# A change to a kernel

A Trainium2 kernel in raw Bass. Each change is traced through the code before it is run; then its result is given, and at the end why.

## The inputs

From the reference program:

~~~python
kernel_name = 'mk_seq_preln_d1_jaxref_r4_6f2c23'
~~~

The reference program's inputs, by name, type and shape:

~~~text
L0_attn_x: float32 [2, 2048, 256]
L0_attn_Wq: float32 [256, 256]
L0_attn_bq: float32 [256]
L0_attn_Wk: float32 [256, 256]
L0_attn_bk: float32 [256]
L0_attn_Wv: float32 [256, 256]
L0_attn_bv: float32 [256]
L0_attn_Wo: float32 [256, 256]
L0_attn_bo: float32 [256]
L0_ffn_gate_w: float32 [8, 256]
L0_ffn_up_w: float32 [8, 256, 256]
L0_ffn_up_b: float32 [8, 256]
L0_ffn_down_w: float32 [8, 256, 256]
L0_ffn_down_b: float32 [8, 256]
L0_ffn_sh_up_w: float32 [256, 256]
L0_ffn_sh_up_b: float32 [256]
L0_ffn_sh_down_w: float32 [256, 256]
L0_ffn_sh_down_b: float32 [256]
~~~

## The kernel

This version passes the check below. Parts that the changes do not touch are left out, as marked.

~~~python
from contextlib import ExitStack
import concourse.bass as bass
from concourse import mybir
P = 128
ALU = mybir.AluOpType
ACT = mybir.ActivationFunctionType
AX_X = mybir.AxisListType.X
F32 = mybir.dt.float32
F32R = mybir.dt.float32r
B, T, D = 2, 2048, 256
H, DH = 16, 16
NE = 8
HID = 256
TOK = 512
CH = TOK // P
NT = B * T // TOK
TPB = T // TOK
KC = D // P
HG = 4
NG = H // HG
HH = H // KC
SLOT = 32
VW = DH + 1
EPS_LN = 1e-5
EPS_DEN = 1e-6
GAP = [
    [("CORE", 0), ("AV", 0)],
    [("CORE", 1), ("U", 0), ("AV", 1)],
    [("CORE", 2), ("T", 0), ("AV", 2)],
    [("CORE", 3), ("U", 1), ("OT", 0), ("AV", 3)],
    [("CORE", 4), ("T", 1), ("OP", 0), ("AV", 4)],
    [("CORE", 5), ("U", 2), ("OT", 1), ("AV", 5)],
    [("CORE", 6), ("T", 2), ("OP", 1), ("AV", 6)],
    [("CORE", 7), ("OT", 2), ("X2T", 0), ("AV", 7)],
    [("U", 3), ("T", 3), ("OP", 2)],
    [("X2T", 1), ("OT", 3)],
    [("X2T", 2), ("OP", 3)],
    [("LN1", 0), ("LN1", 1)],
    [("Q", 0), ("X2T", 3)],
    [("LG", 0), ("Q", 1)],
    [("LGT", 0), ("K", 0)],
    [("K", 1), ("REXP", 0), ("EXP", 0), ("EXP", 1)],
    [("MAP", 0), ("MAP", 1), ("V", 0)],
    [("V", 1)],
    [("KT", 0)],
    [("KT", 1)],
]
GAPS = len(GAP)
FRONT = ("LN1", "Q", "K", "EXP", "MAP", "V", "KT")
FRONT_ORDER = [p for products in GAP for p in products if p[0] in FRONT]
NO_BANK = ("AV", "LG", "LGT", "EXP", "REXP", "MAP")
STATS_AT = 8
BEFORE_LN1 = 9
MAP_AT = 16
ROUTE_AT = 16
def assign_banks():
    bank_of, place, count, last = {}, {}, [0, 0], 1
    for products in GAP:
        for name, k in products:
            if name in NO_BANK:
                continue
            for product in ([("A", 2 * k), ("A", 2 * k + 1)] if name == "CORE" else [(name, k)]):
                last = k % 2 if product in FRONT_ORDER else 1 - last
                bank_of[product] = last
                place[product] = count[last]
                count[last] += 1
    return bank_of, place, count
BANK, PLACE, PER_STEP = assign_banks()
FRONT_BANKED = [p for p in FRONT_ORDER if p[0] not in NO_BANK]
FIRST = {p: [q for q in FRONT_BANKED if BANK[q] == BANK[p]].index(p) for p in FRONT_BANKED}
FIRST_FRONT = [("LN1", 0), ("LN1", 1), ("Q", 0), ("Q", 1), ("EXP", 0), ("MAP", 0), ("K", 0), ("K", 1), ("EXP", 1),
               ("MAP", 1), ("V", 0), ("V", 1), ("KT", 0), ("KT", 1)]
assert [p for p in FIRST_FRONT if p[0] not in NO_BANK] == FRONT_BANKED
FIRST_COUNT = [len([q for q in FRONT_BANKED if BANK[q] == b]) for b in range(2)]
ATT_MATS = ("q", "k", "v", "o")
NUM_STAGE = 2
NUM_ATT = len(ATT_MATS) + 1
OB_PER_TILE = CH + 1
ROUTER_STEPS = 23
def build(nc, x, w_att, w_up, w_down, w_gate, b_qk, b_vo, b_up, b_down, ident_in, causal_in, rank_in, out):
    with ExitStack() as ctx:
        def sb(name, shape, dtype=F32):
            return ctx.enter_context(nc.sbuf_tensor(name, shape, dtype))
        def sem(name):
            return ctx.enter_context(nc.semaphore(name))
        att_hi = [sb(f"w{m}_hi", [P, KC, D], F32R) for m in ATT_MATS]
        att_lo = [sb(f"w{m}_lo", [P, KC, D], F32R) for m in ATT_MATS]
        up_hi = sb("up_hi", [P, NE + 1, KC, HID], F32R)
        up_lo = sb("up_lo", [P, NE + 1, KC, HID], F32R)
        down_hi = sb("down_hi", [P, NE + 1, KC, D], F32R)
        down_lo = sb("down_lo", [P, NE + 1, KC, D], F32R)
        gate_hi = sb("gate_hi", [P, KC, P], F32R)
        gate_lo = sb("gate_lo", [P, KC, P], F32R)
        bdown_hi = sb("bdown_hi", [P, D], F32R)
        bdown_lo = sb("bdown_lo", [P, D], F32R)
        stages = sb("stages", [P, NUM_STAGE, KC * D])
        stage = [stages[:, i, :] for i in range(NUM_STAGE)]
# ... lines 98 to 108 left out
        xn = xn_q[:, :].rearrange("p (c d) -> p c d", c=CH)
        q_map = xn_q[:, :].rearrange("p (k n) -> p k n", k=KC)
        xT_hi = sb("xT_hi", [P, KC, TOK], F32R)
        xT_lo = sb("xT_lo", [P, KC, TOK], F32R)
        q_diag = sb("q_diag", [P, 2, H, P])
        k_map = sb("k_map", [P, KC, TOK])[:, :, :]
        k_tok = sb("k_tok", [P, CH, D])
        v_slot = sb("v_slot", [P, CH, H, SLOT])
        work = sb("work", [P, 2, TOK])
        above = {"Q": k_tok[:, :, :].rearrange("p (k j) d -> p k (j d)", k=KC), "K": work[:, :, :]}
        state = sb("state", [P, 2, KC, HH * SLOT])
        carry = sb("carry", [P, 2, H, VW])
# ... lines 121 to 140 left out
        shares = sb("shares", [P, CH, NE])
        comb = sb("comb", [P, CH, SLOT])
        combT = sb("combT", [P, TOK], F32R)
        h = stages[:, :, :].rearrange("p i (k n) -> p (i k) n", n=TOK)
        assert NUM_STAGE * KC * D == KC * TOK
        h_hi = [sb(f"h_hi{i}", [P, KC, TOK], F32R) for i in range(2)]
        h_lo = sb("h_lo", [P, KC, TOK], F32R)
        ab = [ctx.enter_context(nc.psum_tensor(f"ab{i}", [P, TOK], F32)) for i in range(2)]
        ob = ctx.enter_context(nc.psum_tensor("ob", [P, TOK], F32))
        cb = ctx.enter_context(nc.psum_tensor("cb", [P, TOK], F32))
        zb = [ctx.enter_context(nc.psum_tensor(f"zb{i}", [P, TOK], F32)) for i in range(KC)]
        yb = [ctx.enter_context(nc.psum_tensor(f"yb{i}", [P, TOK], F32)) for i in range(KC)]
# ... lines 153 to 157 left out
        zeroed = sem("zeroed")
# ... lines 159 to 169 left out
        below_ready, exp_ready = sem("below_ready"), sem("exp_ready")
        queries_mapped, keys_mapped = sem("queries_mapped"), sem("keys_mapped")
        q_spread = [sem(f"q_spread{i}") for i in range(2)]
        state_ready = sem("state_ready")
        group_done = sem("group_done")
# ... lines 175 to 183 left out
        h_hi_ready, h_lo_ready = sem("h_hi_ready"), sem("h_lo_ready")
        h_half_used = sem("h_half_used")
        y_full = sem("y_full")
        y_taken = sem("y_taken")
        shares_ready = sem("shares_ready")
        out_stored = sem("out_stored")
        def f32(ap):
            return ap.bitcast(F32)
        primed = {id(s): n for s, n in ((y_taken, 2), (h_ready, 2), (h_lo_ready, 2), (h_half_used, 1), (y_full, 1), (combT_ready, 1),
                                         (cb_full, 1), (out_stored, 16))}
        def after(s, signals):
            if isinstance(signals, int):
                signals = max(signals, 0)
            return signals + primed.get(id(s), 0)
        def part_from_wait(eng):
            eng.nop(nofuse=True)
        def bank(product):
            return ab[BANK[product]]
        def before(product, t):
            b = BANK[product]
            if product not in FRONT_ORDER:
                left_out = 0
                if isinstance(t, int) and t == NT - 1:
                    left_out = len([q for q in FRONT_BANKED if BANK[q] == b and PLACE[q] < PLACE[product]])
                return FIRST_COUNT[b] + PER_STEP[b] * t + PLACE[product] - left_out
            if isinstance(t, int) and t <= 0:
                return FIRST[product] if t == 0 else -1
            return FIRST_COUNT[b] + PER_STEP[b] * (t - 1) + PLACE[product]
        def at_free(product, t):
            n = before(product, t)
            return max(n, 0) if isinstance(n, int) else n
        def at_full(product, t):
            if isinstance(t, int) and t < 0:
                return 0
            return before(product, t) + 1
        def other_bank(product, earlier):
            return BANK[product] != BANK[earlier]
        def full_sem(product):
            return ab_full[BANK[product]]
        def free_sem(product):
            return ab_free[BANK[product]]
# ... lines 225 to 231 left out
        def stage_index(n):
            return n if n < NUM_ATT else (n - NUM_ATT) % NUM_STAGE
        def staged(n):
            width = mats[n][2].shape[2]
            i = stage_index(n)
            if i < NUM_STAGE:
                flat = stage[i]
            else:
                flat = x2[:, 0, :, :].rearrange("p c d -> p (c d)")[:, KC * D * (i - NUM_STAGE):KC * D * (i - NUM_STAGE + 1)] \
                    if i < NUM_STAGE + 2 else x2[:, 1, 0:KC, :].rearrange("p c d -> p (c d)")
            return flat[:, 0:KC * width].rearrange("p (k n) -> p k n", k=KC)
        def loads_of_stage(n):
            return len([m for m in range(n + 1) if stage_index(m) == stage_index(n)])
        def mats_of_gap(g):
            per = -(-(len(mats) - NUM_ATT) // (GAPS - 2))
            first = NUM_ATT + per * g
            return range(min(first, len(mats)), min(first + per, len(mats)))
        block = ctx.enter_context(nc.Block())
        @block.sync
        def _(sp):
# ... lines 252 to 255 left out
            def load_mat(n):
                if n >= NUM_ATT:
                    last = max(m for m in range(n) if stage_index(m) == stage_index(n))
                    sp.wait_ge(mat_lo, last + 1)
                    sp.wait_ge(mat_hi, last + 1)
                sp.dma_start(staged(n), mats[n][2]).then_inc(stage_loaded[stage_index(n)], 16)
            def load_x(t):
                sp.dma_start(x_in[:, t % 2, :, :], x_rows[t]).then_inc(x_loaded, 16)
            def spread_q(t, c):
                if c == 0:
                    sp.wait_ge(queries_mapped, t + 1)
                    sp.wait_ge(zeroed, after(zeroed, 1))
                sp.wait_ge(group_done, after(group_done, NG * CH * t + NG * (c - 1)))
                for i in range(HH):
                    sp.dma_start(q_diag[DH * i:DH * (i + 1), c % 2, :, :].rearrange(
                        "p (k i) n -> p i k n", k=KC)[:, i, :, :],
                        q_map[DH * i:DH * (i + 1), :, P * c:P * (c + 1)]).then_inc(q_spread[c % 2], 16)
            def step(t_core, t_front, t_exp):
                spread_q(t_core, 2)
                spread_q(t_core, 3)
                if t_front is not None:
                    if not (isinstance(t_front, int) and t_front + 1 >= NT):
                        sp.wait_ge(free_sem(("OP", CH - 1)), at_full(("OP", CH - 1), t_core))
                        load_x(t_front + 1)
                    spread_q(t_front, 0)
                    spread_q(t_front, 1)
                if t_exp is not None:
                    store(t_exp)
            def store(t):
                sp.wait_ge(y_taken, after(y_taken, 2 * (NE + 1) * (t + 1)))
                sp.dma_start(out_rows[t], x2[:, t % 2, :, :]).then_inc(out_stored, 16)
            sp.sem_inc(y_taken, 2)
# ... lines 288 to 300 left out
            for dst, src in consts:
                sp.dma_start(dst, src).then_inc(const_loaded, 16)
            for n in range(3, NUM_ATT):
                load_mat(n)
# ... lines 305 to 308 left out
            for g in range(GAPS):
# ... lines 310 to 318 left out
                if g == 17:
                    spread_q(1, 0)
                    spread_q(1, 1)
            with sp.Fori(1, NT - 2) as t:
                step(t, t + 1, t - 1)
            step(NT - 2, NT - 1, NT - 3)
            step(NT - 1, None, NT - 2)
            store(NT - 1)
            sp.wait_ge(out_stored, after(out_stored, 16 * NT))
        @block.gpsimd
        def _(pool):
            def input_rstd(t):
                pool.wait_ge(ln1_var, t + 1)
                pool.tensor_tensor(rstd1[:, :], var1[:, :], minus_half[:, :], ALU.pow).then_inc(ln1_rstd, 1)
            pool.memset(minus_half[:, :], -0.5).then_inc(half_set, 1)
            pool.memset(carry[:, :, :, :], 0.0)
            pool.memset(comb[:, :, :], 0.0)
            pool.memset(v_slot[:, :, :, :], 0.0).then_inc(slots_zeroed, 1)
            pool.wait_ge(half_set, 1)
            input_rstd(0)
            pool.memset(q_diag[:, :, :, :], 0.0)
            pool.memset(state[:, :, :, :], 0.0)
            pool.memset(f32(combT[:, :]), 0.0).then_inc(zeroed, 1)
            pool.wait_ge(zeroed, 1)
            def split_lo(n):
                pool.wait_ge(mat_hi, n + 1)
                pool.tensor_tensor(mats[n][1], staged(n), f32(mats[n][0]), ALU.subtract).then_inc(mat_lo, 1)
            def bias_input(t):
                pool.wait_ge(xn_ready, t + 1)
                pool.tensor_tensor(x_in[:, t % 2, :, :], x_in[:, t % 2, :, :],
                                   bvo[:, 1:2, :].to_broadcast([P, CH, D]), ALU.add).then_inc(x_biased, 1)
            def map_keys(t):
                pool.wait_ge(exp_ready, 2 * (t + 1))
                pool.tensor_tensor(k_map, k_map, above["K"], ALU.add).then_inc(keys_mapped, 1)
            def step(t_core, t_front, t_exp):
                for g in range(GAPS):
                    for name, c in GAP[g]:
                        if name == "OP" and t_core is not None:
                            pool.wait_ge(ln2_var, CH * t_core + c + 1)
                            pool.tensor_tensor(rstd[:, c:c + 1], var[:, c:c + 1], minus_half[:, c:c + 1],
                                               ALU.pow).then_inc(ln2_rstd, 1)
                    if g == STATS_AT and t_front is not None:
                        input_rstd(t_front)
                    if g == BEFORE_LN1 + 1 and t_front is not None:
                        bias_input(t_front)
                    if g == MAP_AT and t_front is not None:
                        map_keys(t_front)
                    if t_exp is None:
                        for n in mats_of_gap(g):
                            split_lo(n)
            map_keys(0)
            pool.wait_ge(const_loaded, 16 * 5)
            bias_input(0)
            pool.wait_ge(mat_lo, NUM_ATT)
            step(0, 1, None)
            with pool.Fori(1, NT - 1) as t:
                step(t, t + 1, t - 1)
            step(NT - 1, None, NT - 2)
        @block.tensor
        def _(pe):
            def split_product(dst, w_hi, w_lo, x_hi, x_lo, first, last):
                pe.matmul(dst, w_hi, x_hi, start=first, stop=False)
                pe.matmul(dst, w_hi, x_lo, start=False, stop=False)
                return pe.matmul(dst, w_lo, x_hi, start=False, stop=last)
            def project(name, k, t):
                m = ATT_MATS.index(name.lower())
                pe.wait_ge(free_sem((name, k)), at_free((name, k), t))
                for kc in range(KC):
                    last = split_product(bank((name, k))[:, :], att_hi[m][:, kc, P * k:P * (k + 1)],
                                         att_lo[m][:, kc, P * k:P * (k + 1)], xT_hi[:, kc, :], xT_lo[:, kc, :],
                                         kc == 0, kc == KC - 1)
                last.then_inc(full_sem((name, k)), 1)
            def core(c, half, t):
                groups = (2 * half, 2 * half + 1)
                if half == 0:
                    if c % 2 == 0:
                        pe.wait_ge(q_spread[0], 16 * HH * (2 * t + c // 2 + 1))
                    else:
                        pe.wait_ge(q_spread[1], 16 * HH * (2 * t + c // 2 + 1))
                    pe.wait_ge(keys_mapped, t + 1)
                for g in groups:
                    k = g * HG // HH
                    pe.wait_ge(free_sem(("A", NG * c + g)), at_free(("A", NG * c + g), t))
                    pe.matmul(bank(("A", NG * c + g))[:, :], k_map[:, k, P * c:P * (c + 1)],
                              q_diag[:, c % 2, HG * g:HG * (g + 1), :], start=True, stop=True)\
                        .then_inc(full_sem(("A", NG * c + g)), 1)
                if half == 0:
                    pe.wait_ge(ob_free, after(ob_free, OB_PER_TILE * t + c))
                    if c == 0:
                        pe.wait_ge(router, after(router, ROUTER_STEPS * t))
                        pe.wait_ge(state_ready, t + 1)
                    else:
                        pe.wait_ge(free_sem(("U", c - 1)), at_full(("U", c - 1), t))
                for g in groups:
                    k = g * HG // HH
                    for i in range(HG):
                        head = HG * g + i
                        at = SLOT * (head % HH)
                        pe.matmul(ob[SLOT * i:SLOT * (i + 1), P * g:P * (g + 1)], state[:, c % 2, k, at:at + SLOT],
                                  q_diag[:, c % 2, head, :], start=g == 0, stop=False, skip_group_check=True)
            def outputs(c, half, t):
                for g in (2 * half, 2 * half + 1):
                    pe.wait_ge(free_sem(("A", NG * c + g)), at_full(("A", NG * c + g), t))
                    for i in range(HG):
                        last = pe.matmul(ob[SLOT * i:SLOT * (i + 1), P * g:P * (g + 1)],
                                         v_slot[:, c, HG * g + i, :], work[:, g % 2, P * i:P * (i + 1)],
                                         start=False, stop=True, skip_group_check=True)
                    last.then_inc(group_done, 1)
            def attention_product(name, c, t):
# ... lines 428 to 468 left out
                if name == "V":
                    pe.wait_ge(free_sem(product), at_free(product, t))
                    if isinstance(t, int) and t == 0:
                        pe.wait_ge(mat_lo, ATT_MATS.index("v") + 1)
                    for j in range(2):
                        at = P * (2 * c + j)
# ... lines 475 to 478 left out
                if name == "KT":
                    pe.wait_ge(keys_mapped, t + 1)
                    pe.wait_ge(free_sem(product), at_free(product, t))
                    for j in range(2):
# ... lines 483 to 495 left out
                if name == "T":
                    pe.wait_ge(ob_free, OB_PER_TILE * t + c + 1)
                    pe.wait_ge(free_sem(product), at_free(product, t))
                    for g in range(NG):
                        last = pe.transpose(dst[:, P * g:P * (g + 1)], o_slot[:, P * g:P * (g + 1)], ident[:, :])
                if name == "OT":
                    if other_bank(product, ("T", c)):
                        pe.wait_ge(free_sem(("T", c)), at_full(("T", c), t))
                    pe.wait_ge(free_sem(product), at_free(product, t))
                    for k in range(KC):
                        last = pe.transpose(dst[:, P * k:P * (k + 1)], o_tok[:, P * k:P * (k + 1)], ident[:, :])
                if name == "OP":
                    if c == 0 and isinstance(t, int) and t == 0:
# ... lines 509 to 512 left out
                    for kc in range(KC):
                        last = split_product(dst[:, 0:D], oT_hi[:, kc, :], oT_lo[:, kc, :],
                                             att_hi[3][:, kc, :], att_lo[3][:, kc, :], kc == 0, kc == KC - 1)
                if name == "X2T":
                    pe.wait_ge(x2n_ready, CH * t + c + 1)
                    pe.wait_ge(free_sem(product), at_free(product, t))
                    for k in range(KC):
                        last = pe.transpose(dst[:, P * k:P * (k + 1)], x2n[:, P * k:P * (k + 1)], ident[:, :])
                last.then_inc(full_sem(product), 1)
            def attention_gap(g, t_core, t_front):
                for name, c in GAP[g]:
                    t = t_front if (name, c) in FRONT_ORDER else t_core
                    if t is not None:
                        attention_product(name, c, t)
            def up(e, t):
                for m in range(KC):
                    pe.wait_ge(h_ready, after(h_ready, KC * ((NE + 1) * t + e - 1) + m + 1))
                    for kc in range(KC):
                        last = split_product(zb[m][:, :], up_hi[:, e, kc, P * m:P * (m + 1)],
                                             up_lo[:, e, kc, P * m:P * (m + 1)], x2T_hi[:, t % 2, kc, :],
                                             x2T_lo[:, t % 2, kc, :], kc == 0, kc == KC - 1)
                    last.then_inc(z_full, 1)
            def share_transpose(t):
                pe.wait_ge(router, ROUTER_STEPS * (t + 1))
                pe.wait_ge(combT_ready, after(combT_ready, t))
                for j in range(CH):
                    last = pe.transpose(cb[0:SLOT, P * j:P * (j + 1)], comb[:, j, :], ident[:, :])
                last.then_inc(cb_full, 1)
            def down(e, t):
                n = (NE + 1) * t + e
                if e == NE:
                    pe.wait_ge(combT_ready, after(combT_ready, t + 1))
                for k in range(KC):
                    pe.wait_ge(h_lo_ready, after(h_lo_ready, KC * n + k + 1))
                    for c in range(CH):
                        dst = yb[c // 2][:, D * (c % 2):D * (c % 2 + 1)]
                        if k == 0 and c % 2 == 0:
                            pe.wait_ge(y_taken, after(y_taken, 2 * (n - 1) + c // 2 + 1))
                        first = k == 0 and c % 2 == 0
                        if e == NE and k == 0:
                            shares = combT[:, P * c:P * (c + 1)]
                            pe.matmul(dst, shares, bdown_hi[:, :], start=first, stop=False, skip_group_check=True)
                            pe.matmul(dst, shares, bdown_lo[:, :], start=False, stop=False, skip_group_check=True)
                            first = False
                        hi, lo = h_hi[e % 2][:, k, P * c:P * (c + 1)], h_lo[:, k, P * c:P * (c + 1)]
                        pe.matmul(dst, hi, down_hi[:, e, k, :], start=first, stop=False, skip_group_check=True)
                        pe.matmul(dst, hi, down_lo[:, e, k, :], start=False, stop=False, skip_group_check=True)
                        last = pe.matmul(dst, lo, down_hi[:, e, k, :], start=False, stop=k == KC - 1,
                                         skip_group_check=True)
                        if k == KC - 1 and c % 2 == 1:
                            last.then_inc(y_full, 1)
                    if k == 0:
                        last.then_inc(h_half_used, 1)
            def step(t_core, t_front, t_exp):
                for g in range(GAPS):
                    attention_gap(g, t_core, t_front)
                    if t_exp is None:
                        continue
                    e = g // 2
                    if e <= NE and g % 2 == 0:
                        up(e, t_exp)
                        if e == 0:
                            share_transpose(t_exp)
                    if e <= NE and g % 2 == 1:
                        if e > 0:
                            down(e - 1, t_exp)
                    if g == GAPS - 1:
                        down(NE, t_exp)
            pe.wait_ge(ident_loaded, 16)
            for name, c in FIRST_FRONT:
                attention_product(name, c, 0)
            step(0, 1, None)
            pe.wait_ge(mat_lo, len(mats))
            pe.wait_ge(small_lo, 1)
            pe.wait_ge(slots_set, 1)
            pe.wait_ge(small_hi, 1)
            with pe.Fori(1, NT - 1) as t:
                step(t, t + 1, t - 1)
            step(NT - 1, None, NT - 2)
            step(None, None, NT - 1)
        @block.scalar
        def _(act):
            def split_hi(n):
                act.wait_ge(stage_loaded[stage_index(n)], 16 * loads_of_stage(n))
                act.activation(mats[n][0], staged(n), ACT.Copy).then_inc(mat_hi, 1)
            def attention_product(name, c, t):
# ... lines 599 to 610 left out
                if name == "EXP":
                    z = (q_map, k_map)[c]
                    act.wait_ge(below_ready, 2 * KC * t + KC * (c + 1))
                    act.activation(z, z, ACT.Exp, scale=-1.0).then_inc(exp_ready, 1)
                if name == "KT":
                    act.wait_ge(full_sem(product), at_full(product, t))
# ... lines 617 to 643 left out
                if name == "REXP":
                    act.wait_ge(router, after(router, ROUTER_STEPS * t + 2))
                    act.activation(r_e[:, :, :], r_a[:, :, :], ACT.Exp).then_inc(router_exp, 1)
            def attention_gap(g, t_core, t_front):
                for name, c in GAP[g]:
                    t = t_front if (name, c) in FRONT_ORDER else t_core
                    if t is not None:
                        attention_product(name, c, t)
            def hidden(e, t):
                n = (NE + 1) * t + e
                for m in range(KC):
                    act.wait_ge(z_full, KC * n + m + 1)
                    act.wait_ge(h_lo_ready, after(h_lo_ready, KC * (n - 1) + m + 1))
                    act.activation(h[:, m, :], zb[m][:, :], ACT.Silu,
                                   bias=bup[:, KC * e + m:KC * e + m + 1]).then_inc(h_ready, 1)
            def hidden_hi(e, t):
                n = (NE + 1) * t + e
                last = n - 1 if e == 0 else n - 2
                for m in range(KC):
                    act.wait_ge(h_ready, after(h_ready, KC * n + m + 1))
                    if m == 0:
                        act.wait_ge(h_half_used, after(h_half_used, last + 1))
                    else:
                        act.wait_ge(y_full, after(y_full, 2 * (last + 1)))
                    act.activation(h_hi[e % 2][:, m, :], h[:, m, :], ACT.Copy).then_inc(h_hi_ready, 1)
            def step(t_core, t_front, t_exp):
                for g in range(GAPS):
                    attention_gap(g, t_core, t_front)
                    if t_exp is None:
                        for n in mats_of_gap(g):
                            split_hi(n)
                        continue
                    e = g // 2
                    if e <= NE and g % 2 == 1:
                        hidden_hi(e, t_exp)
                    if e <= NE and g % 2 == 0:
                        hidden(e, t_exp)
                        if e == 0:
                            act.wait_ge(cb_full, after(cb_full, t_exp + 1))
                            act.activation(combT[0:SLOT, :], cb[0:SLOT, :], ACT.Copy).then_inc(combT_ready, 1)
            split_hi(0)
            split_hi(1)
# ... lines 686 to 691 left out
            act.wait_ge(const_loaded, 16 * 5)
            act.activation(bdown_hi[:, :], x2[:, 1, CH - 1, :], ACT.Copy).then_inc(small_hi, 1)
            step(0, 1, None)
            act.wait_ge(small_lo, 1)
            act.wait_ge(zeroed, 1)
            act.wait_ge(mat_lo, len(mats))
            with act.Fori(1, NT - 1) as t:
                step(t, t + 1, t - 1)
            step(NT - 1, None, NT - 2)
            step(None, None, NT - 1)
        @block.vector
        def _(dve):
            def per_token(ap, n):
                return ap.unsqueeze(2).to_broadcast([P, CH, n])
            def input_stats(t):
                dve.wait_ge(x_loaded, 16 * (t + 1))
                dve.wait_ge(ln1_rstd, after(ln1_rstd, t))
                for c in range(CH):
                    last = dve.bn_stats(stats1[:, c, :], x_in[:, t % 2, c, :])
                last.then_inc(ln1_stats, 1)
                dve.wait_ge(ln1_stats, t + 1)
                part_from_wait(dve)
                for c in range(CH):
                    last = dve.bn_aggr(mv1[:, c, :], stats1[:, c, :])
                last.then_inc(ln1_mean, 1)
                dve.wait_ge(ln1_mean, t + 1)
                dve.tensor_scalar(var1[:, :], mv1[:, :, 1], EPS_LN, None, ALU.add).then_inc(ln1_var, 1)
            def norm_input(t):
                dve.wait_ge(ln1_rstd, t + 1)
                dve.wait_ge(q_spread[0], after(q_spread[0], 32 * HH * t))
                dve.wait_ge(q_spread[1], after(q_spread[1], 32 * HH * t))
                for c in range(CH):
                    last = dve.tensor_scalar(xn[:, c, :], x_in[:, t % 2, c, :], mv1[:, c, 0:1], rstd1[:, c:c + 1],
                                             ALU.subtract, ALU.mult)
                last.then_inc(xn_ready, 1)
            def attention_product(name, c, t):
                product = (name, c)
                if name == "LN1":
                    dve.wait_ge(xT_hi_ready, KC * t + c + 1)
                    dve.tensor_tensor(xT_lo[:, c, :], bank(product)[:, :], f32(xT_hi[:, c, :]),
                                      ALU.subtract).then_inc(free_sem(product), 1)
                if name == "MAP" and c == 0:
                    dve.wait_ge(exp_ready, 2 * t + 1)
                    dve.tensor_tensor(q_map, q_map, above["Q"], ALU.add).then_inc(queries_mapped, 1)
                if name == "V":
                    dve.wait_ge(full_sem(product), at_full(product, t))
                    if c == 0:
                        dve.wait_ge(group_done, after(group_done, NG * CH * t))
                    dve.tensor_tensor(v_slot[:, 2 * c:2 * c + 2, :, 0:DH],
                                      bank(product)[:, :].rearrange("p (j h d) -> p j h d", j=2, h=H),
                                      bvo[:, 0:1, :].rearrange("p j (h d) -> p j h d", h=H).to_broadcast(
                                          [P, 2, H, DH]), ALU.add).then_inc(free_sem(product), 1)
                if name == "U":
                    if c == 0:
                        dve.wait_ge(state_ready, t + 1)
                    else:
                        dve.wait_ge(free_sem(("U", c - 1)), at_full(("U", c - 1), t))
                        dve.wait_ge(group_done, after(group_done, NG * (CH * t + c)))
                    dve.wait_ge(full_sem(product), at_full(product, t))
                    dst = slots((c + 1) % 2) if c < CH - 1 else carry[:, 1, :, :]
                    dve.tensor_tensor(dst, bank(product)[:, 0:H * VW].rearrange("p (h w) -> p h w", h=H),
                                      slots(c % 2), ALU.add).then_inc(free_sem(product), 1)
                if name == "CORE":
                    for i in range(2):
# ... lines 756 to 774 left out
                if name == "OT":
                    dve.wait_ge(oT_hi_ready, CH * t + c + 1)
                    dve.tensor_tensor(oT_lo[:, :, :], bank(product)[:, 0:D].rearrange("p (k n) -> p k n", k=KC),
                                      f32(oT_hi[:, :, :]), ALU.subtract).then_inc(free_sem(product), 1)
                if name == "OP":
                    n = CH * t + c + 1
# ... lines 781 to 784 left out
                    dve.tensor_tensor(x2[:, t % 2, c, :], bank(product)[:, 0:D], x_in[:, t % 2, c, :],
                                      ALU.add).then_inc(free_sem(product), 1)
                    dve.wait_ge(free_sem(product), at_full(product, t))
                    part_from_wait(dve)
# ... lines 789 to 792 left out
                    dve.wait_ge(ln2_mean, after(ln2_mean, n))
                    dve.tensor_scalar(var[:, c:c + 1], mv[:, c, 1:2], EPS_LN, None, ALU.add).then_inc(ln2_var, 1)
                if name == "X2T":
                    dve.wait_ge(x2T_hi_ready, CH * t + c + 1)
                    dve.tensor_tensor(x2T_lo[:, t % 2, :, P * c:P * (c + 1)],
                                      bank(product)[:, 0:D].rearrange("p (k n) -> p k n", k=KC),
                                      f32(x2T_hi[:, t % 2, :, P * c:P * (c + 1)]),
                                      ALU.subtract).then_inc(free_sem(product), 1)
                if name == "LGT":
                    dve.wait_ge(ob_logitsT, t + 1)
                    route(0, t)
            def slots(i):
                return state[:, i, :, :].rearrange("p k (h s) -> p (k h) s", s=SLOT)[:, :, 0:VW]
            def take_state(t):
                dve.wait_ge(free_sem(("U", CH - 1)), at_full(("U", CH - 1), t - 1))
                dve.wait_ge(group_done, after(group_done, NG * CH * t))
                dve.tensor_copy(slots(0), carry[:, (t % TPB + TPB - 1) // TPB, :, :]).then_inc(state_ready, 1)
            def norm_residual(c, t):
                n = CH * t + c + 1
                dve.wait_ge(ln2_rstd, after(ln2_rstd, n))
                if c > 0:
                    dve.wait_ge(full_sem(("X2T", c - 1)), at_full(("X2T", c - 1), t))
                dve.tensor_scalar(x2n[:, :], x2[:, t % 2, c, :], mv[:, c, 0:1], rstd[:, c:c + 1],
                                  ALU.subtract, ALU.mult).then_inc(x2n_ready, 1)
            def route(part, t):
                done = [0, 2, 8, 16][part:part + 1]
                def then(ins):
                    done[0] += 1
                    ins.then_inc(router, 1)
                    dve.wait_ge(router, after(router, ROUTER_STEPS * t + done[0]))
                lgT = ob[:, 0:CH * NE].rearrange("p (c e) -> p c e", c=CH)
                m, s, rs, p1, at1, p2, at2, tot = (r_s[:, i, :] for i in range(8))
                if part == 0:
                    then(dve.tensor_reduce(m, lgT, AX_X, ALU.max))
                    then(dve.tensor_tensor(r_a[:, :, :], lgT, per_token(m, NE), ALU.subtract))
                if part == 1:
                    dve.wait_ge(router_exp, t + 1)
                    then(dve.tensor_reduce(s, r_e[:, :, :], AX_X, ALU.add))
                    then(dve.reciprocal(rs, s))
                    then(dve.tensor_tensor(r_p[:, :, :], r_e[:, :, :], per_token(rs, NE), ALU.mult))
                    then(dve.tensor_reduce(p1, r_p[:, :, :], AX_X, ALU.max))
                    then(dve.tensor_tensor(r_b[:, :, :], r_p[:, :, :], per_token(p1, NE), ALU.is_equal))
                    then(dve.tensor_tensor(r_b[:, :, :], r_b[:, :, :], rank[:, :, :], ALU.mult))
                if part == 2:
                    then(dve.tensor_reduce(at1, r_b[:, :, :], AX_X, ALU.max))
                    then(dve.tensor_tensor(r_first[:, :, :], r_b[:, :, :], per_token(at1, NE), ALU.is_equal))
                    then(dve.scalar_tensor_tensor(out=r_rest[:, :, :], in0=r_first[:, :, :], scalar=-2.0,
                                                  in1=r_p[:, :, :], op0=ALU.mult, op1=ALU.add))
                    then(dve.tensor_reduce(p2, r_rest[:, :, :], AX_X, ALU.max))
                    then(dve.tensor_tensor(r_b[:, :, :], r_rest[:, :, :], per_token(p2, NE), ALU.is_equal))
                    then(dve.tensor_tensor(r_b[:, :, :], r_b[:, :, :], rank[:, :, :], ALU.mult))
                    then(dve.tensor_reduce(at2, r_b[:, :, :], AX_X, ALU.max))
                    then(dve.tensor_tensor(r_b[:, :, :], r_b[:, :, :], per_token(at2, NE), ALU.is_equal))
                if part == 3:
                    then(dve.tensor_tensor(r_b[:, :, :], r_b[:, :, :], r_first[:, :, :], ALU.add))
                    then(dve.tensor_tensor(r_b[:, :, :], r_b[:, :, :], r_p[:, :, :], ALU.mult))
                    then(dve.scalar_tensor_tensor(out=tot, in0=p1, scalar=1e-20, in1=p2, op0=ALU.add, op1=ALU.add))
                    then(dve.reciprocal(rs, tot))
                    then(dve.tensor_tensor(r_b[:, :, :], r_b[:, :, :], per_token(rs, NE), ALU.mult))
                    dve.wait_ge(cb_full, after(cb_full, t))
                    then(dve.tensor_copy(comb[:, :, 0:NE].bitcast(F32R), r_b[:, :, :]))
                    then(dve.tensor_tensor(comb[:, :, NE:2 * NE].bitcast(F32R), r_b[:, :, :], comb[:, :, 0:NE],
                                           ALU.subtract))
                    assert done[0] == ROUTER_STEPS
            def attention_gap(g, t_core, t_front):
                if g == 0 and t_core is not None:
                    take_state(t_core)
                for name, c in GAP[g]:
                    t = t_front if (name, c) in FRONT_ORDER else t_core
                    if t is not None:
                        attention_product(name, c, t)
                if g + 1 < GAPS and t_core is not None:
                    for name, c in GAP[g + 1]:
                        if name == "X2T":
                            norm_residual(c, t_core)
            def hidden_lo(e, t):
                n = (NE + 1) * t + e
                for m in range(KC):
                    dve.wait_ge(h_hi_ready, KC * n + m + 1)
                    if m == 0:
                        dve.wait_ge(h_half_used, after(h_half_used, n))
                    else:
                        dve.wait_ge(y_full, after(y_full, 2 * n))
                    dve.tensor_tensor(h_lo[:, m, :], h[:, m, :], f32(h_hi[e % 2][:, m, :]),
                                      ALU.subtract).then_inc(h_lo_ready, 1)
            def take_shares(t):
                dve.wait_ge(router, ROUTER_STEPS * (t + 1))
                dve.tensor_copy(shares[:, :, :], r_b[:, :, :]).then_inc(shares_ready, 1)
            def add_expert(e, t):
                for c in range(CH):
                    if c % 2 == 0:
                        dve.wait_ge(y_full, after(y_full, 2 * ((NE + 1) * t + e) + c // 2 + 1))
                    if c == 0 and e == 0:
                        dve.wait_ge(shares_ready, t + 1)
                    at = x2[:, t % 2, c, :]
                    ins = dve.scalar_tensor_tensor(out=at, in0=yb[c // 2][:, D * (c % 2):D * (c % 2 + 1)],
                                                   scalar=shares[:, c, e:e + 1], in1=at, op0=ALU.mult, op1=ALU.add)
                    if c % 2 == 1:
                        ins.then_inc(y_taken, 1)
            def add_shared(t):
                for j in range(2):
                    dve.wait_ge(y_full, after(y_full, 2 * ((NE + 1) * t + NE) + j + 1))
                    at = x2[:, t % 2, 2 * j:2 * j + 2, :]
                    dve.tensor_tensor(at, yb[j][:, :].rearrange("p (j d) -> p j d", j=2), at,
                                      ALU.add).then_inc(y_taken, 1)
            def step(t_core, t_front, t_exp):
                for g in range(GAPS):
                    attention_gap(g, t_core, t_front)
                    if t_exp is not None and g > 0 and g % 2 == 0:
                        hidden_lo(g // 2 - 1, t_exp)
                    if t_exp is not None and g == 0:
                        take_shares(t_exp)
                    if t_exp is not None and g >= 4 and g % 2 == 0:
                        add_expert(g // 2 - 2, t_exp)
                    if g == STATS_AT and t_front is not None:
                        input_stats(t_front)
                    if g == BEFORE_LN1 and t_front is not None:
                        norm_input(t_front)
                    if ROUTE_AT <= g < ROUTE_AT + 3 and t_core is not None:
                        route(1 + g - ROUTE_AT, t_core)
                if t_exp is not None:
                    add_shared(t_exp)
            def split_lo(n):
                dve.wait_ge(mat_hi, n + 1)
                dve.tensor_tensor(mats[n][1], staged(n), f32(mats[n][0]), ALU.subtract).then_inc(mat_lo, 1)
            input_stats(0)
            dve.wait_ge(slots_zeroed, 1)
            dve.memset(v_slot[:, :, :, DH:VW], 1.0)
            dve.memset(comb[:, :, 2 * NE:2 * NE + 1], 1.0).then_inc(slots_set, 1)
            norm_input(0)
            dve.wait_ge(bias_loaded, 16)
            dve.tensor_scalar(bqk_minus[:, :], bqk[:, :], -1.0, None, ALU.mult).then_inc(slots_set, 1)
            split_lo(0)
            split_lo(1)
            for name, c in FIRST_FRONT:
                attention_product(name, c, 0)
                if (name, c) == ("LN1", 1):
                    split_lo(2)
                if (name, c) == ("MAP", 0):
                    for n in range(3, NUM_ATT):
                        split_lo(n)
                    dve.wait_ge(const_loaded, 16 * 5)
            dve.wait_ge(small_hi, 1)
            dve.tensor_tensor(bdown_lo[:, :], x2[:, 1, CH - 1, :], f32(bdown_hi[:, :]), ALU.subtract).then_inc(small_lo, 1)
            step(0, 1, None)
            with dve.Fori(1, NT - 1) as t:
                step(t, t + 1, t - 1)
            step(NT - 1, None, NT - 2)
            step(None, None, NT - 1)
def kernel(**inputs):
    import numpy as np
    import concourse.bacc as bacc
    from concourse.bass_utils import run_bass_kernel_spmd as run
    a = {k: np.ascontiguousarray(v) for k, v in inputs.items()}
    def by_rows(w):
        w = w.reshape(w.shape[:-2] + (KC, P, w.shape[-1]))
        return np.ascontiguousarray(np.swapaxes(w, -3, -2))
    gate = np.zeros((D, P), np.float32)
    gate[:, :NE] = a["L0_ffn_gate_w"].T
    b_down = np.zeros((P, D), np.float32)
    b_down[0:NE] = a["L0_ffn_down_b"]
# ... lines 954 to 969 left out
    }
    nc = bacc.Bacc("TRN2", target_bir_lowering=False, num_devices=1)
    args = [nc.dram_tensor(name, v.shape, mybir.dt.from_np(v.dtype), kind="ExternalInput").ap()
            for name, v in arrays.items()]
    out = nc.dram_tensor("out", (B * T, D), F32, kind="ExternalOutput").ap()
# ... lines 975 to 978 left out
~~~

## The check

Each version is built for the chip and then run in the instruction-level simulator with its race detector on. The run must end, and the outputs must be finite and agree with the reference within bounds. A version can fail by a data race, a semaphore race, a deadlock, NaN or inf, wrong values, a read of memory that it has not written, or a refusal by the build. The simulator fills memory that was never written with NaN and refuses most reads of bytes that still belong to an earlier tile.

## Change 1, to the kernel above

~~~diff
--- before.py
+++ after.py
@@ -41,9 +41,9 @@
     [("LGT", 0), ("K", 0)],
     [("K", 1), ("REXP", 0), ("EXP", 0), ("EXP", 1)],
     [("MAP", 0), ("MAP", 1), ("V", 0)],
-    [("V", 1)],
     [("KT", 0)],
-    [("KT", 1)],
+    [("V", 1), ("KT", 1)],
+    [],
 ]
 GAPS = len(GAP)
 FRONT = ("LN1", "Q", "K", "EXP", "MAP", "V", "KT")
@@ -51,8 +51,7 @@
 NO_BANK = ("AV", "LG", "LGT", "EXP", "REXP", "MAP")
 STATS_AT = 8
 BEFORE_LN1 = 9
-MAP_AT = 16
-ROUTE_AT = 16
+ROUTE_AT = (16, 18, 19)
 def assign_banks():
     bank_of, place, count, last = {}, {}, [0, 0], 1
     for products in GAP:
@@ -69,7 +68,7 @@
 FRONT_BANKED = [p for p in FRONT_ORDER if p[0] not in NO_BANK]
 FIRST = {p: [q for q in FRONT_BANKED if BANK[q] == BANK[p]].index(p) for p in FRONT_BANKED}
 FIRST_FRONT = [("LN1", 0), ("LN1", 1), ("Q", 0), ("Q", 1), ("EXP", 0), ("MAP", 0), ("K", 0), ("K", 1), ("EXP", 1),
-               ("MAP", 1), ("V", 0), ("V", 1), ("KT", 0), ("KT", 1)]
+               ("MAP", 1), ("V", 0), ("KT", 0), ("V", 1), ("KT", 1)]
 assert [p for p in FIRST_FRONT if p[0] not in NO_BANK] == FRONT_BANKED
 FIRST_COUNT = [len([q for q in FRONT_BANKED if BANK[q] == b]) for b in range(2)]
 ATT_MATS = ("q", "k", "v", "o")
@@ -347,9 +346,16 @@
                 pool.wait_ge(xn_ready, t + 1)
                 pool.tensor_tensor(x_in[:, t % 2, :, :], x_in[:, t % 2, :, :],
                                    bvo[:, 1:2, :].to_broadcast([P, CH, D]), ALU.add).then_inc(x_biased, 1)
-            def map_keys(t):
-                pool.wait_ge(exp_ready, 2 * (t + 1))
-                pool.tensor_tensor(k_map, k_map, above["K"], ALU.add).then_inc(keys_mapped, 1)
+            def hidden_lo(e, t):
+                n = (NE + 1) * t + e
+                for m in range(KC):
+                    pool.wait_ge(h_hi_ready, KC * n + m + 1)
+                    if m == 0:
+                        pool.wait_ge(h_half_used, after(h_half_used, n))
+                    else:
+                        pool.wait_ge(y_full, after(y_full, 2 * n))
+                    pool.tensor_tensor(h_lo[:, m, :], h[:, m, :], f32(h_hi[e % 2][:, m, :]),
+                                      ALU.subtract).then_inc(h_lo_ready, 1)
             def step(t_core, t_front, t_exp):
                 for g in range(GAPS):
                     for name, c in GAP[g]:
@@ -357,16 +363,15 @@
                             pool.wait_ge(ln2_var, CH * t_core + c + 1)
                             pool.tensor_tensor(rstd[:, c:c + 1], var[:, c:c + 1], minus_half[:, c:c + 1],
                                                ALU.pow).then_inc(ln2_rstd, 1)
+                    if t_exp is not None and g > 0 and g % 2 == 0:
+                        hidden_lo(g // 2 - 1, t_exp)
                     if g == STATS_AT and t_front is not None:
                         input_rstd(t_front)
                     if g == BEFORE_LN1 + 1 and t_front is not None:
                         bias_input(t_front)
-                    if g == MAP_AT and t_front is not None:
-                        map_keys(t_front)
                     if t_exp is None:
                         for n in mats_of_gap(g):
                             split_lo(n)
-            map_keys(0)
             pool.wait_ge(const_loaded, 16 * 5)
             bias_input(0)
             pool.wait_ge(mat_lo, NUM_ATT)
@@ -542,18 +547,20 @@
                 n = (NE + 1) * t + e
                 if e == NE:
                     pe.wait_ge(combT_ready, after(combT_ready, t + 1))
+                    for c in range(CH):
+                        dst = yb[c // 2][:, D * (c % 2):D * (c % 2 + 1)]
+                        if c % 2 == 0:
+                            pe.wait_ge(y_taken, after(y_taken, 2 * (n - 1) + c // 2 + 1))
+                        shares = combT[:, P * c:P * (c + 1)]
+                        pe.matmul(dst, shares, bdown_hi[:, :], start=c % 2 == 0, stop=False, skip_group_check=True)
+                        pe.matmul(dst, shares, bdown_lo[:, :], start=False, stop=False, skip_group_check=True)
                 for k in range(KC):
                     pe.wait_ge(h_lo_ready, after(h_lo_ready, KC * n + k + 1))
                     for c in range(CH):
                         dst = yb[c // 2][:, D * (c % 2):D * (c % 2 + 1)]
-                        if k == 0 and c % 2 == 0:
+                        first = e < NE and k == 0 and c % 2 == 0
+                        if first:
                             pe.wait_ge(y_taken, after(y_taken, 2 * (n - 1) + c // 2 + 1))
-                        first = k == 0 and c % 2 == 0
-                        if e == NE and k == 0:
-                            shares = combT[:, P * c:P * (c + 1)]
-                            pe.matmul(dst, shares, bdown_hi[:, :], start=first, stop=False, skip_group_check=True)
-                            pe.matmul(dst, shares, bdown_lo[:, :], start=False, stop=False, skip_group_check=True)
-                            first = False
                         hi, lo = h_hi[e % 2][:, k, P * c:P * (c + 1)], h_lo[:, k, P * c:P * (c + 1)]
                         pe.matmul(dst, hi, down_hi[:, e, k, :], start=first, stop=False, skip_group_check=True)
                         pe.matmul(dst, hi, down_lo[:, e, k, :], start=False, stop=False, skip_group_check=True)
@@ -730,9 +737,10 @@
                     dve.wait_ge(xT_hi_ready, KC * t + c + 1)
                     dve.tensor_tensor(xT_lo[:, c, :], bank(product)[:, :], f32(xT_hi[:, c, :]),
                                       ALU.subtract).then_inc(free_sem(product), 1)
-                if name == "MAP" and c == 0:
-                    dve.wait_ge(exp_ready, 2 * t + 1)
-                    dve.tensor_tensor(q_map, q_map, above["Q"], ALU.add).then_inc(queries_mapped, 1)
+                if name == "MAP":
+                    z, relu, done = ((q_map, above["Q"], queries_mapped), (k_map, above["K"], keys_mapped))[c]
+                    dve.wait_ge(exp_ready, 2 * t + c + 1)
+                    dve.tensor_tensor(z, z, relu, ALU.add).then_inc(done, 1)
                 if name == "V":
                     dve.wait_ge(full_sem(product), at_full(product, t))
                     if c == 0:
@@ -865,16 +873,6 @@
                     for name, c in GAP[g + 1]:
                         if name == "X2T":
                             norm_residual(c, t_core)
-            def hidden_lo(e, t):
-                n = (NE + 1) * t + e
-                for m in range(KC):
-                    dve.wait_ge(h_hi_ready, KC * n + m + 1)
-                    if m == 0:
-                        dve.wait_ge(h_half_used, after(h_half_used, n))
-                    else:
-                        dve.wait_ge(y_full, after(y_full, 2 * n))
-                    dve.tensor_tensor(h_lo[:, m, :], h[:, m, :], f32(h_hi[e % 2][:, m, :]),
-                                      ALU.subtract).then_inc(h_lo_ready, 1)
             def take_shares(t):
                 dve.wait_ge(router, ROUTER_STEPS * (t + 1))
                 dve.tensor_copy(shares[:, :, :], r_b[:, :, :]).then_inc(shares_ready, 1)
@@ -897,19 +895,21 @@
                                       ALU.add).then_inc(y_taken, 1)
             def step(t_core, t_front, t_exp):
                 for g in range(GAPS):
-                    attention_gap(g, t_core, t_front)
-                    if t_exp is not None and g > 0 and g % 2 == 0:
-                        hidden_lo(g // 2 - 1, t_exp)
+                    experts_first = g >= 18
+                    if not experts_first:
+                        attention_gap(g, t_core, t_front)
                     if t_exp is not None and g == 0:
                         take_shares(t_exp)
                     if t_exp is not None and g >= 4 and g % 2 == 0:
                         add_expert(g // 2 - 2, t_exp)
+                    if experts_first:
+                        attention_gap(g, t_core, t_front)
                     if g == STATS_AT and t_front is not None:
                         input_stats(t_front)
                     if g == BEFORE_LN1 and t_front is not None:
                         norm_input(t_front)
-                    if ROUTE_AT <= g < ROUTE_AT + 3 and t_core is not None:
-                        route(1 + g - ROUTE_AT, t_core)
+                    if g in ROUTE_AT and t_core is not None:
+                        route(1 + ROUTE_AT.index(g), t_core)
                 if t_exp is not None:
                     add_shared(t_exp)
             def split_lo(n):
~~~

### Trace

1. The hunks in order.
 - GAP: gap 17 becomes KT0, gap 18 becomes V1 then KT1, gap 19 becomes empty. This touches the ab banks and their full/free semaphores.
 - `MAP_AT` goes, and `ROUTE_AT` becomes the tuple (16, 18, 19).
 - FIRST_FRONT: KT0 now comes before V1.
 - Pool: `map_keys` and its two calls go. `hidden_lo` arrives (h, h_hi, h_lo; h_hi_ready, h_half_used, y_full, h_lo_ready), called at even g > 0.
 - PE `down`: the shares products of expert NE move ahead of the k loop (yb, combT, bdown, y_taken).
 - DVE: MAP handles both c (q_map, k_map, above, exp_ready, queries_mapped, keys_mapped). `hidden_lo` goes. In gap 18 `add_expert` precedes `attention_gap`. Routing indexes the tuple.

2. Does the GAP order shift banks or counts? `last = k % 2 if product in FRONT_ORDER` puts V0 and KT0 in bank 0, V1 and KT1 in bank 1. Bank 0 order stays V0, KT0; bank 1 order stays V1, KT1. PLACE, FIRST and PER_STEP are therefore unchanged. The assert compares FIRST_FRONT with V0, KT0, V1, KT1 in both lists and holds. An empty list in gap 19 still gives GAPS = 20, so `mats_of_gap` is unchanged.

3. MAP on DVE. MAP0 waits exp_ready ≥ 2t+1 and MAP1 waits ≥ 2t+2. ACT raises exp_ready in the order EXP0, EXP1, both in FIRST_FRONT and in gap 15, so the counts match. The removed Pool wait was also `2 * (t + 1)`, so above["K"] is covered as it was. All operands are SBUF. At t = 0 DVE stands at MAP1 until EXP1, which needs K0 and K1. Their weights were split by `split_lo(1)` before the FIRST_FRONT loop, so DVE does not block its own supplier. KT waits `keys_mapped`, t+1, now raised behind MAP0 on the same engine. VectorE is a strict FIFO by the Trainium skill's PSUM page, but that page alone does not give completion. The ACT lines that write k_tok for KT and read after MAP0 are partly left out, so any further wait there cannot be judged.

4. V1 after KT0. V1's v_slot write relies on the group_done wait taken by V0, issued earlier on DVE. KT0 is evacuated by ACT in bank 0 and does not touch V1's bank. PE gap 18 issues V1, then KT1 waits bank 1 free, which DVE raises in gap 18 after `add_expert(7)`. That needs down(7), issued by PE at g = 17, before V1. No cycle.

5. Routing. Part 1 runs at g = 16, part 2 at 18, part 3 at 19. `done` starts at 2, 8, 16 and ends at 23. `route` part 1 waits router_exp from REXP in gap 15. `share_transpose` in the next step waits `ROUTER_STEPS * (t + 1)`. DVE's `take_shares` at the next step's g = 0 follows part 3. Sound.

6. `down` for e = NE. With n = 9t+8, the waits are y_taken 2·(n−1)+1 for yb[0] and +2 for yb[1], each before the first write of that bank. `start=c % 2 == 0` clears the whole bank's bits at c = 0 and c = 2. By the Trainium skill's PSUM page the odd half then finds clear bits and overwrites, and later products without start add. In the k loop `first` is False for NE, so nothing is cleared again. h_half_used and y_full are raised as often as before. combT is awaited first. Sound.

7. `hidden_lo` on Pool, legality and reuse. h is a view of stages, and h_hi and h_lo are SBUF, so Pool touches no PSUM. A float32r output of a subtraction is what Pool's `split_lo` already writes. ACT's `hidden` rewrites h[m] only after h_lo_ready for n−1. Pool rewrites h_lo[0] after h_half_used for n downs, and h_lo[1] after y_full 2n. Both cover PE's reads.

8. Does Pool's order close a cycle? Take t_exp = 0, t_core = 1.
 - g = 2: `hidden_lo(0)` needs ACT's `hidden_hi(0)` at g = 1.
 - g = 4: Pool takes OP0's rstd, which needs PE gap 4, issued after down(0) at g = 3, fed by Pool at g = 2. Then `hidden_lo(1)` needs down(0).
 - g = 8: OP2, `hidden_lo(3)` needing down(2) at PE g = 7, then `input_rstd`, needing DVE's stats at g = 8.
 - g = 18: `hidden_lo(8)` needs down(7) at PE g = 17.
 Every need points to an earlier gap, or to the same gap on an engine not waiting on Pool. The middle trips run.

9. Does Pool run `hidden_lo` for every t_exp? NT = 4096/512 = 8. Pool's tail, untouched by the diff, is `step(0, 1, None)`, `with pool.Fori(1, NT - 1) as t: step(t, t + 1, t - 1)`, `step(NT - 1, None, NT - 2)`. The t_exp values are None, then 0 to 5 for t = 1..6, then 6. After that comes `@block.tensor`. PE, ACT and DVE each end with a further `step(None, None, NT - 1)`, which carries t_exp = 7. Pool has none. Formerly Pool had no work for that step; DVE's `hidden_lo` in its own final step did it, and that is removed.

10. Count it. h_lo_ready is primed with 2, and Pool adds KC = 2 for each of 9 experts over 7 tiles: 126, total 128. In the last step PE's `down(0, 7)` has n = 63 and waits `after(h_lo_ready, KC * n + k + 1)` = 126 + 0 + 1 + 2 = 129. The remaining printed increments of h_lo_ready are only the prime and Pool's `hidden_lo`, so 129 never comes. ACT's `hidden(1, 7)` has n = 64 and waits 2·63 + 1 + 2 = 129 too. DVE's `add_expert(0, 7)` waits for a y_full that down(0, 7) would raise. SP's `store(7)` waits y_taken for all 8 tiles. All four engines stop while Pool has ended.

11. Anything met earlier? The lost DVE wait on h_hi_ready could have ordered other DVE accesses. The x2 updates wait on y_full themselves, comb waits on cb_full, and x2T_lo reuse follows `add_shared`, which waits down(NE). No unordered pair appears in printed lines.

12. Weighing. The earlier places close on printed waits. The missing final Pool step is certain on every schedule: h_lo_ready halts at 128 against a wait for 129. The expected outcome is a hang in the last expert step.

Verdict before the run: it deadlocks (chance of passing: 2 in 100).

### Result

The version failed with a data race.

~~~text
RaceCondition: Single-core race (core 0)
WRITE(state) without proper synchronization with prior op WRITE(state) which is Pool instruction #12, but this WRITE is only synchronized with Pool instructions through #10.
Prior Instruction I-359 :  PL Memset out=[dt.float32@state_set:[[1024, 128], [1, 1024]]] mode=Const constant=0 
Current Instruction I-4023 : DVE TensorCopy wait:S[group_done]>=0 out=[dt.float32@state_set:[[1024, 128], [32, 16], [1, 17]]] in=[dt.float32@carry_set:[[544, 128], [1, 272]]]  update:S[state_ready]++1
~~~

## Trying a fix

The message sets DVE's copy into `state`, which is `take_state(0)`, against Pool instruction #12, the memset of `state`; DVE is synchronized only through Pool #10. The copy's waits reach nothing of Pool at t = 0, its printed one being `group_done` >= 0. Before the change, `map_keys(0)` on Pool stood behind `zeroed` and raised `keys_mapped`; KT on PE awaited it, and ACT's KT and `small_hi` likely carried the order to DVE. Raising `keys_mapped` from DVE in MAP cut that path. A repair must give DVE a wait on `zeroed` before `step(0, 1, None)`; once suffices, as the memset runs once. PE is covered by SP's wait and `q_spread`, ACT by its own. Separately, steps 9 and 10 found Pool's missing last expert step, mended too.

~~~diff
--- before.py
+++ after.py
@@ -380,4 +380,5 @@
                 step(t, t + 1, t - 1)
             step(NT - 1, None, NT - 2)
+            step(None, None, NT - 1)
         @block.tensor
         def _(pe):
@@ -934,4 +935,5 @@
                     dve.wait_ge(const_loaded, 16 * 5)
             dve.wait_ge(small_hi, 1)
+            dve.wait_ge(zeroed, 1)
             dve.tensor_tensor(bdown_lo[:, :], x2[:, 1, CH - 1, :], f32(bdown_hi[:, :]), ALU.subtract).then_inc(small_lo, 1)
             step(0, 1, None)
~~~

`zeroed` is raised once, after the memset of `state`, and Pool needs only DVE's early `input_stats(0)` for it, so the new wait orders the copy and closes no cycle. Pool's added step runs only `hidden_lo`, bringing `h_lo_ready` to 2 + 2·9·8 = 146, the last count PE awaits. The remaining risk is another ordering that the moved `hidden_lo` or `map_keys` supplied to a left-out line; the printed accesses show none. Chance of passing: 80 in 100.

The patched version passed the check.

The run confirms both hunks together: the check ends with no race and no hang, though the patched version was not run on a chip. Neither hunk was tested alone, so the need for Pool's added step rests on the count. The wait on `zeroed` runs once, at start-up, and no part of the change is given up. "A repair must give DVE a wait on `zeroed`" is too strict: the memset of `state` could instead move ahead of the memset of `v_slot`, whose signal `slots_zeroed` DVE already awaits. "its printed one being `group_done` >= 0" is false: `take_state` also prints a wait on `free_sem(("U", CH - 1))`, likewise 0. ACT's part in the old order was guessed.

## Why change 1 failed

The rule comes from the message: a write must be ordered after an earlier write of the same bytes by another engine. Before the change, the `keys_mapped` increment of `map_keys(0)`, a Pool instruction behind the memset, protected the copy, by way of PE's KT and ACT lines that are partly left out.

The second rule comes from the count of step 10: an engine that takes over a signal must run each step whose waits count it.

For the reported pair, only the checker objects: `carry[:, 0]` is zero, so both writes store zeros in the shared bytes. Later reads and the U writes likely follow `q_spread`, whose DMA waits for `zeroed`.

The trace in hindsight. Step 3 saw `keys_mapped` move from Pool to DVE and checked the counts, the exp_ready waits, the operands' memory and DVE's own supplier. It did not ask what the Pool increment also carried. Step 11, "No unordered pair appears in printed lines", is false. It looked at the h_hi_ready wait and not at `state`. DVE's printed waits before `take_state(0)` name no Pool signal after `ln1_rstd`, and `act.wait_ge(zeroed, 1)` stands after ACT's `step(0, 1, None)`. Step 12's "The earlier places close on printed waits" is false for the same reason, so its expected hang is not the first failure.

The hang of steps 9 and 10 recounts correctly. No run showed it, since the race is met in the first step and the patched version already has Pool's `step(None, None, NT - 1)`. On a chip that missing step would hang PE's `down(0, 7)`.

To carry over. When a signal's producer moves to another engine, list the earlier reads and writes that the old producer's increment ordered through its waiters, start-up memsets included. For each whose bytes another engine touches later, where either access is a write, find an order that remains. Then check that the new producer raises the signal in each step whose waits count it, the last one included.
